# Convolution, top-2 expert routing with capacity, and channel attention

A Trainium2 kernel in Tile, and a series of changes to it. Each change is traced through the code, then its result is given.

The kernel convolves and normalises image patches, stores the token rows in the DRAM tile `xf`, and chooses two of eight experts per token. For each expert `search` bisects a threshold so that at most `cap` tokens stay, and `listing` builds the list of token ids and gates and puts each kept token's row number in `s1f` or `s2f`. `expert` runs two matmul layers on chunks of up to 512 gathered tokens and stores the gated rows in the DRAM tile `yf`, while `tick` interleaves routing steps, most of them for later experts. Afterwards `gather` fetches every token's two rows of `yf` by `slot1` and `slot2`, `total` adds them to the token, and the result feeds a second convolution and a channel attention. The waits that order conflicting accesses between engines and DMAs are generated from the recorded accesses to each tile, in program order.

## The inputs

The reference program's inputs, by name, type and shape:

~~~text
x: float32 [32, 128, 56, 56]
L0_conv_dw_kernel: float32 [128, 1, 7, 7]
L0_conv_dw_bias: float32 [128]
L0_conv_ln_gamma: float32 [128]
L0_conv_ln_beta: float32 [128]
L0_conv_Wg: float32 [128, 8]
L0_conv_bg: float32 [8]
L0_conv_W1: float32 [8, 128, 512]
L0_conv_b1: float32 [8, 512]
L0_conv_W2: float32 [8, 512, 128]
L0_conv_b2: float32 [8, 128]
L0_conv_layer_scale: float32 [128, 1, 1]
L1_conv_conv_w: float32 [64, 128, 3, 3]
L1_conv_bn1_g: float32 [64]
L1_conv_bn1_b: float32 [64]
L1_conv_bn1_m: float32 [64]
L1_conv_bn1_v: float32 [64]
L1_conv_cg1_w: float32 [4, 64, 1, 1]
L1_conv_cg1_b: float32 [4]
L1_conv_cgbn_g: float32 [4]
L1_conv_cgbn_b: float32 [4]
L1_conv_cgbn_m: float32 [4]
L1_conv_cgbn_v: float32 [4]
L1_conv_cg2_w: float32 [64, 4, 1, 1]
L1_conv_cg2_b: float32 [64]
L1_conv_tau: float32 [8, 1, 1]
~~~

## The kernel

This version passes the check below. Parts that the changes do not touch are left out, as marked.

~~~python
from contextlib import ExitStack
import concourse.bass as bass
import concourse.tile as tile
from concourse import mybir
from concourse._compat import with_exitstack
F32 = mybir.dt.float32
I32 = mybir.dt.int32
AF = mybir.ActivationFunctionType
ALU = mybir.AluOpType
AX = mybir.AxisListType
PSUM = bass.MemoryType.PSUM
DRAM = bass.MemoryType.DRAM
C = 128
H = W = 56
RP = 59
XL = 62 * RP + 6
NQ = H * RP
INT0 = 3 * RP + 3
NT = H // 2
E = 8
FF = 512
DD = 64
KF = 29
NPIX = H * W
P8 = 8
NB = H // P8
NP = NB * NB
NCB = NB + 1
PK = P8 * (P8 + 6)
PKS = PK, 6 * (P8 + 6)
CB = 8
BIG = 1.0e30
def interior(ap, h0, nh):
    at = INT0 + h0 * RP
    return ap[:, at : at + nh * RP].rearrange("p (h w) -> p h w", w=RP)[:, :, 0:W]
def rowbc(ap, n):
    return ap.rearrange("(o c) -> o c", o=1).broadcast_to([n, ap.shape[0]])
@with_exitstack
def conv_seq_kernel(ctx: ExitStack, tc: tile.TileContext, t: dict, out: bass.AP, dbg: dict):
    nc = tc.nc
    NI = t["xp"].shape[0]
    HI = NI // 2
    J = HI * NP
    cap = int(1.25 * (NI * NPIX) / E)
    NSLOT = E * cap
    assert NI % 4 == 0 and cap % 4 == 0
    const = ctx.enter_context(tc.tile_pool(name="const", bufs=1))
    route = ctx.enter_context(tc.tile_pool(name="route", bufs=1))
    route2 = ctx.enter_context(tc.tile_pool(name="route2", bufs=1))
    dram = ctx.enter_context(tc.tile_pool(name="dram", bufs=1, space=DRAM))
    banks = tc.tile_pool(name="psum", bufs=8, space=PSUM)
    psum = banks.__enter__()
    def bank(name):
        return psum.tile([128, 512], F32, tag="bank", name=name)
    def load(pool, name, shape, src, eng=None):
        s = pool.tile(shape, F32, name=name, tag=name)
        (eng or nc.sync).dma_start(out=s, in_=src)
        return s
    ident = load(const, "ident", [128, 128], t["ident"])
    ones = const.tile([128, 128], F32, name="ones")
    nc.vector.memset(ones, 1.0)
    eps6 = const.tile([128, 1], F32, name="eps6")
    nc.vector.memset(eps6, 1.0e-6)
    xf = dram.tile([J * 128, C], F32, name="xf")
    yf = dram.tile([NSLOT + 1, C], F32, name="yf")
    xfv = xf.rearrange("(j p) c -> p j c", p=128)
    rkey = tc.tile_pool(name="rkey", bufs=1)
    rk = rkey.__enter__()
    key = rk.tile([128, E, J], F32, name="key")
    firsts = [rk.tile([128, J], F32, name=f"first{r}") for r in (1, 2)]
    w2 = rk.tile([128, J], F32, name="w2")
    TG = 2 * NP
    with tc.tile_pool(name="a1", bufs=1) as a1, tc.tile_pool(name="a2", bufs=2) as a2, tc.tile_pool(
        name="a3", bufs=3
    ) as a3, tc.tile_pool(name="a4", bufs=4) as a4:
        dwbB = load(a1, "dwbB", [128, C], rowbc(t["dw_bias"], 128))
# ... lines 77 to 83 left out
        def conv(g, c0, y):
            xt = a3.tile([PK, CB, 4 * NCB * NB], F32, name="xt")
            nc.sync.dma_start(out=xt, in_=t["x8"][g, c0 // CB])
            wts = [a3.tile([k, CB, P8 * P8], F32, name=f"wt{b}") for b, k in enumerate(PKS)]
            for b in range(2):
                nc.sync.dma_start(out=wts[b], in_=t[f"wt{b}"][c0 // CB])
            xv = xt.rearrange("k c (h n q) -> k c h n q", h=2, n=2)
            for c4 in range(0, CB, 4):
                ps = bank("psa")
                for c in range(4):
                    for b in range(2):
                        for h in range(2):
# ... lines 96 to 101 left out
                            )
                cs = slice(c0 + c4, c0 + c4 + 4)
                nc.vector.tensor_tensor(
                    out=y[:, :, cs],
# ... lines 106 to 109 left out
        def block(g, y, lg, t0, n):
            yb = y[:, t0 : t0 + n, :]
            sd = a4.tile([128, n], F32, name="sd", tag="sd")
            nb = a4.tile([128, n], F32, name="nb", tag="nb")
            made = {}
            def stats():
                st = a2.tile([128, n, 6], F32, name="st", tag="st")
# ... lines 117 to 119 left out
                df = a2.tile([128, n], F32, name="df", tag="df")
                nc.vector.tensor_tensor(out=df, in0=me, in1=mo, op=ALU.subtract)
                nc.vector.tensor_tensor(out=nb, in0=me, in1=mo, op=ALU.add)
                nc.vector.tensor_tensor(out=sd, in0=qe, in1=qo, op=ALU.add)
# ... lines 124 to 132 left out
            def norm():
                for i in range(n):
                    yi = y[:, t0 + i, :]
                    nc.scalar.activation(
                        yi, yi, AF.Identity, scale=sd[:, i : i + 1], bias=nb[:, i : i + 1]
                    )
            def affine():
                for w, op in ((gB, ALU.mult), (bB, ALU.add)):
                    nc.vector.tensor_tensor(
                        out=yb, in0=yb, in1=w.unsqueeze(1).broadcast_to([128, n, C]), op=op
                    )
                nc.scalar.dma_start(out=xfv[:, g * TG + t0 : g * TG + t0 + n, :], in_=yb)
            def across():
                made["yT"] = []
                for i0 in range(0, n, 4):
                    ni = min(4, n - i0)
                    pt = bank("pyt")
                    for i in range(ni):
                        nc.tensor.transpose(pt[:, i * 128 : (i + 1) * 128], y[:, t0 + i0 + i, :], ident)
                    yT = a4.tile([C, 512], F32, name="yT")
                    nc.scalar.activation(
                        yT[:, : ni * 128], pt[:, : ni * 128], AF.Identity, scale=gC, bias=bC
                    )
                    made["yT"].append(yT)
            if n == 16:
                def logits():
# ... lines 159 to 168 left out
                    lq = made["lq"] = a2.tile([128, 512], F32, name="lq")
                    nc.scalar.copy(lq, pq)
                def back():
                    pl = bank("pl")
                    for i in range(4):
                        nc.tensor.transpose(
                            pl[:, i * 128 : (i + 1) * 128], made["lq"][:, i * 128 : (i + 1) * 128], ident
                        )
                    nc.vector.tensor_tensor(
                        out=lg[:, t0 : t0 + n, :].rearrange("p (k i) e -> p i k e", i=4),
                        in0=pl.rearrange("p (i k e) -> p i k e", i=4, k=4)[:, :, :, :E],
                        in1=bgB.unsqueeze(1).unsqueeze(1).broadcast_to([128, 4, 4, E]),
                        op=ALU.add,
                    )
            else:
                def logits():
                    pl = made["pl"] = bank("pl")
                    for i in range(n):
                        nc.tensor.matmul(
                            pl[:, i * E : (i + 1) * E],
                            lhsT=made["yT"][i // 4][:, i % 4 * 128 : (i % 4 + 1) * 128],
                            rhs=wg[:, :E],
                            start=True,
                            stop=True,
                        )
                def back():
                    nc.vector.tensor_tensor(
                        out=lg[:, t0 : t0 + n, :],
                        in0=made["pl"][:, : n * E].rearrange("p (t e) -> p t e", e=E),
                        in1=bgB.unsqueeze(1).broadcast_to([128, n, E]),
                        op=ALU.add,
                    )
            return [stats, norm, across, logits, back, affine]
        def choose(g, lg):
            cut = slice(g * TG, (g + 1) * TG)
            bE = [128, TG, E]
            tops, hots = [], []
            cand = a1.tile(bE, F32, name="cand", tag="cand")
            for r in range(2):
                top = a2.tile([128, TG], F32, name=f"top{r}", tag=f"top{r}")
                first = firsts[r][:, cut]
                hot = a1.tile(bE, F32, name=f"hot{r}", tag=f"hot{r}")
                nc.vector.tensor_reduce(out=top, in_=lg, axis=AX.X, op=ALU.max)
                nc.vector.tensor_tensor(
                    out=cand, in0=lg, in1=top.unsqueeze(2).broadcast_to(bE), op=ALU.is_equal
# ... lines 214 to 216 left out
                )
                nc.vector.tensor_reduce(out=first, in_=cand, axis=AX.X, op=ALU.max)
                nc.vector.tensor_tensor(
                    out=hot, in0=cand, in1=first.unsqueeze(2).broadcast_to(bE), op=ALU.is_equal
                )
                if r == 0:
# ... lines 223 to 229 left out
                    )
                tops.append(top)
                hots.append(hot)
            m1, e1 = tops
            nc.vector.tensor_tensor(out=e1, in0=e1, in1=m1, op=ALU.subtract)
            nc.scalar.activation(e1, e1, AF.Exp)
            nc.vector.tensor_scalar(out=e1, in0=e1, scalar1=1.0, scalar2=None, op0=ALU.min)
# ... lines 237 to 248 left out
        NS = C // CB
        BEHIND = 0, 1, 3, 4, 5, 5
        sizes = [16] * (TG // 16) + ([TG % 16] if TG % 16 else [])
        def plan(g, y):
            lg = a2.tile([128, TG, E], F32, name="lg")
            at = {}
            t0 = 0
            for b, n in enumerate(sizes):
                for i, phase in zip(BEHIND, block(g, y, lg, t0, n)):
                    at.setdefault(b * 3 // 2 + i, []).append(phase)
                t0 += n
            last = max(at)
            at[last + 1] = [lambda: choose(g, lg)]
            return at
        behind = {}
        for g in range(HI // 2):
            y = a2.tile([128, TG, C], F32, name="y")
# ... lines 266 to 276 left out
    banks.__exit__(None, None, None)
    psum_c = tc.tile_pool(name="psum_c", bufs=6, space=PSUM)
    psum = psum_c.__enter__()
    psum_r = tc.tile_pool(name="psum_r", bufs=2, space=PSUM)
    psumr = psum_r.__enter__()
    def rbank(name):
        return psumr.tile([128, 512], F32, tag="rbank", name=name)
    slot1 = route2.tile([128, J], I32, name="slot1")
    slot2 = route2.tile([128, J], I32, name="slot2")
    WV = 128 + J
    U = -(-WV // 128)
    NC = -(-cap // 128)
    I16 = mybir.dt.int16
    with tc.tile_pool(name="b1", bufs=1) as b1, tc.tile_pool(name="b2", bufs=2) as b2, tc.tile_pool(
        name="c1", bufs=1
    ) as c1, tc.tile_pool(name="c2", bufs=2) as c2, tc.tile_pool(name="c4", bufs=4) as c4:
        below = load(b1, "below", [128, 128], t["below"])
        order = load(b1, "order", [128, 5, 128], t["order"])
        m_row, m_col, m_below, m_block, m_half = [order[:, i, :] for i in range(5)]
        reset = load(b1, "reset", [128, J], rowbc(t["reset"], 128))
        lane = load(b1, "lane", [128, 1], t["lane"])
        iota = load(b1, "iota", [128, WV], rowbc(t["iota"], 128))
        W1 = load(c1, "W1", [C, E, FF], t["W1"].rearrange("e c f -> c e f"))
        W2 = c1.tile([C, E, FF // C, C], F32, name="W2")
        for e in range(E):
            nc.sync.dma_start(out=W2[:, e], in_=t["W2"][e].rearrange("(k p) c -> p k c", p=C))
        b1t = load(c1, "b1t", [C, E, FF // C], t["b1"].rearrange("(e k) p -> p e k", e=E))
        b2t = load(c1, "b2t", [128, E * C], rowbc(t["b2"].rearrange("e c -> (e c)"), 128))
        lsB = load(c1, "lsB", [C, C], rowbc(t["layer_scale"], C))
        b2v = b2t.rearrange("p (e c) -> p e c", e=E)
        def scale(e):
            nc.vector.tensor_tensor(
                out=W2[:, e], in0=W2[:, e], in1=lsB.unsqueeze(1).broadcast_to([C, FF // C, C]), op=ALU.mult
            )
            nc.vector.tensor_tensor(out=b2v[:, e], in0=b2v[:, e], in1=lsB, op=ALU.mult)
        zrow = c1.tile([1, C], F32, name="zrow")
        nc.vector.memset(zrow, 0.0)
        nc.sync.dma_start(out=yf[NSLOT : NSLOT + 1, :], in_=zrow)
        blocks = b1.tile([128, U, NC], F32, name="blocks")
        for u in range(U):
            nc.vector.tensor_scalar(
                out=blocks[:, u, :], in0=iota[:, :NC], scalar1=float(-u), scalar2=None, op0=ALU.add
            )
        token = b1.tile([128, WV], F32, name="token")
        nc.vector.tensor_scalar(
            out=token, in0=iota, scalar1=-128.0, scalar2=128.0, op0=ALU.add, op1=ALU.mult
        )
        nc.vector.tensor_scalar(out=token, in0=token, scalar1=lane, scalar2=None, op0=ALU.add)
        thr = b1.tile([128, E], F32, name="thr")
        room = b1.tile([128, E], F32, name="room")
        def search(e0, n):
            es = slice(e0, e0 + n)
            part = b2.tile([128, n], F32, name="part", tag="part")
            trial = b2.tile([128, n], F32, name="trial", tag="trial")
            bank_ = {}
            steps = []
            def count(op, at, e):
                junk = b2.tile([128, J], F32, name="junk", tag="junk")
                nc.vector.tensor_scalar(
                    out=junk,
                    in0=key[:, e, :],
                    scalar1=at,
                    scalar2=None,
                    op0=op,
                    op1=ALU.add,
                    accum_out=part[:, e - e0 : e - e0 + 1],
                )
            def settle(k):
                step = 2.0 ** -k
                nc.vector.tensor_scalar(
                    out=trial, in0=bank_["n"][:, :n], scalar1=float(cap), scalar2=step, op0=ALU.is_ge, op1=ALU.mult
                )
                nc.vector.tensor_tensor(out=thr[:, es], in0=thr[:, es], in1=trial, op=ALU.add)
            def begin(k):
                if k == 1:
                    nc.vector.memset(thr[:, es], 0.5)
                else:
                    settle(k - 1)
                nc.vector.tensor_scalar(
                    out=trial, in0=thr[:, es], scalar1=2.0 ** -k, scalar2=None, op0=ALU.add
                )
                count(ALU.is_ge, trial[:, 0:1], e0)
            def total():
                pn = bank_["n"] = rbank("pn")
                nc.tensor.matmul(pn[:, :n], lhsT=ones, rhs=part, start=True, stop=True)
            for k in range(1, 25):
                steps.append(lambda k=k: begin(k))
                for i in range(1, n):
                    steps.append(lambda i=i: count(ALU.is_ge, trial[:, i : i + 1], e0 + i))
                steps.append(total)
            def greater(i):
                if i == 0:
                    settle(24)
                count(ALU.is_gt, thr[:, e0 + i : e0 + i + 1], e0 + i)
            def rooms():
                nc.vector.tensor_scalar(
                    out=room[:, es], in0=bank_["n"][:, :n], scalar1=-1.0, scalar2=float(cap), op0=ALU.mult, op1=ALU.add
                )
            for i in range(n):
                steps.append(lambda i=i: greater(i))
            return steps + [total, rooms]
        HJ = J // 2
        NQB = J // NB
        onesj = b1.tile([128, J], F32, name="onesj")
        nc.vector.memset(onesj, 1.0)
        s1f = b1.tile([128, J], F32, name="s1f")
        s2f = b1.tile([128, J], F32, name="s2f")
        nc.vector.memset(s1f, float(NSLOT))
        nc.vector.memset(s2f, float(NSLOT))
        def listing(e, ids, gates):
            tie = b2.tile([128, J], F32, name="tie")
            keep = b2.tile([128, J], F32, name="keep")
            incl = b2.tile([128, J], F32, name="incl")
            rank = b1.tile([128, J], F32, name="rank")
            rows = b2.tile([128, NQB], F32, name="rows")
            base = b2.tile([128, NQB], F32, name="base")
            total = b2.tile([128, 1], F32, name="total")
            bank_ = {}
            steps = []
            def masks():
                nc.vector.tensor_scalar(
                    out=tie, in0=key[:, e, :], scalar1=thr[:, e : e + 1], scalar2=None, op0=ALU.is_equal
                )
                nc.vector.tensor_scalar(
                    out=keep, in0=key[:, e, :], scalar1=thr[:, e : e + 1], scalar2=None, op0=ALU.is_gt
                )
            steps.append(masks)
            def along(h):
                cut = slice(h * HJ, (h + 1) * HJ)
                bank_["t"], bank_["u"] = rbank("prt"), rbank("pru")
                nc.tensor.matmul(bank_["t"][:, :HJ], lhsT=m_row, rhs=tie[:, cut], start=True, stop=True)
                nc.tensor.matmul(bank_["u"][:, :HJ], lhsT=m_col, rhs=tie[:, cut], start=True, stop=True)
# ... lines 409 to 421 left out
            for h in range(2):
                steps.append(lambda h=h: along(h))
                steps.append(lambda h=h: along2(h))
            def sums():
                nc.vector.tensor_copy(rows, incl.rearrange("p (q c) -> p q c", c=NB)[:, :, NB - 1])
                nc.vector.tensor_reduce(out=total, in_=rows, axis=AX.X, op=ALU.add)
            def rowsums():
                pb = bank_["b"] = rbank("prb")
                nc.tensor.matmul(pb[:, :NQB], lhsT=m_block, rhs=rows, start=True, stop=True)
                nc.tensor.matmul(pb[:, 128 : 128 + NQB], lhsT=m_below, rhs=rows, start=True, stop=True)
                nc.tensor.matmul(pb[:, 256:257], lhsT=m_half, rhs=total, start=True, stop=True)
            def ranks():
                pb = bank_["b"]
                nc.vector.tensor_copy(total, pb[:, 256:257])
                nc.vector.tensor_tensor_scan(
                    out=base, data0=onesj[:, :NQB], data1=pb[:, :NQB], initial=total, op0=ALU.mult, op1=ALU.add
                )
                nc.vector.tensor_tensor(out=base, in0=pb[:, 128 : 128 + NQB], in1=base, op=ALU.add)
                rv = rank.rearrange("p (q c) -> p q c", c=NB)
                nc.vector.tensor_tensor(
                    out=rv, in0=rv, in1=base.unsqueeze(2).broadcast_to([128, NQB, NB]), op=ALU.add
                )
            def kept():
                nc.vector.scalar_tensor_tensor(
                    out=tie, in0=rank, scalar=room[:, e : e + 1], in1=tie, op0=ALU.is_lt, op1=ALU.mult
                )
                nc.vector.tensor_tensor(out=keep, in0=keep, in1=tie, op=ALU.add)
            def before():
                nc.vector.tensor_tensor_scan(
                    out=incl, data0=onesj, data1=keep, initial=0.0, op0=ALU.mult, op1=ALU.add
                )
            start = b2.tile([128, 4], F32, name="start")
            start_i = b2.tile([128, 1], I32, name="start_i")
            def starts():
                pb = bank_["s"] = rbank("pst")
                nc.tensor.matmul(pb[:, :1], lhsT=below, rhs=incl[:, J - 1 : J], start=True, stop=True)
            def starts2():
                pb = bank_["s"]
                nc.vector.tensor_scalar(
                    out=start[:, 0:1], in0=pb[:, :1], scalar1=float(e * cap - NSLOT), scalar2=None, op0=ALU.add
                )
                nc.vector.tensor_copy(start_i, pb[:, :1])
                nc.vector.tensor_single_scalar(start_i, start_i, 127, op=ALU.bitwise_and)
                nc.vector.tensor_copy(start[:, 1:2], start_i)
                nc.vector.tensor_scalar(
                    out=start[:, 2:3], in0=start[:, 1:2], scalar1=-1.0, scalar2=128.0, op0=ALU.mult, op1=ALU.add
                )
                nc.vector.tensor_tensor(out=start[:, 3:4], in0=pb[:, :1], in1=start[:, 1:2], op=ALU.subtract)
                nc.vector.tensor_scalar(
                    out=start[:, 3:4], in0=start[:, 3:4], scalar1=1.0 / 128, scalar2=None, op0=ALU.mult
                )
            v = [b2.tile([128, WV], I16, name=f"v{i}") for i in range(2)]
            mv = b2.tile([128, WV], I16, name="mv")
            bit = b2.tile([128, WV], I16, name="bit")
            gv = b1.tile([128, U * 128], F32, name="gv")
            def shifts():
                nc.vector.memset(v[0][:, :128], 0.0)
                nc.vector.tensor_tensor(out=incl, in0=incl, in1=keep, op=ALU.subtract)
                nc.vector.tensor_tensor(out=rank, in0=iota[:, :J], in1=incl, op=ALU.subtract)
                nc.vector.scalar_tensor_tensor(
                    out=v[0][:, 128:], in0=rank, scalar=start[:, 2:3], in1=keep, op0=ALU.add, op1=ALU.mult
                )
            def gating():
                nc.vector.memset(gv[:, :128], 0.0)
                nc.vector.tensor_copy(gv[:, 128:WV], w2)
                if WV < U * 128:
                    nc.vector.memset(gv[:, WV:], 0.0)
                nc.vector.tensor_scalar(
                    out=tie, in0=firsts[0], scalar1=float(E - e), scalar2=None, op0=ALU.is_equal
                )
                nc.vector.copy_predicated(gv[:, 128:WV], tie.bitcast(I32), key[:, e, :])
            steps += [sums, rowsums, ranks, kept, before, starts, starts2, shifts, gating]
            def move(k):
                a, b = v[k % 2], v[1 - k % 2]
                d = 1 << k
                nc.vector.tensor_single_scalar(bit, a, d, op=ALU.bitwise_and)
                nc.vector.tensor_scalar(out=bit, in0=bit, scalar1=0.0, scalar2=None, op0=ALU.is_gt)
                nc.vector.tensor_tensor(out=mv, in0=a, in1=bit, op=ALU.mult)
                nc.vector.tensor_tensor(out=b, in0=a, in1=mv, op=ALU.subtract)
                nc.vector.tensor_tensor(
                    out=b[:, : WV - d], in0=b[:, : WV - d], in1=mv[:, d:], op=ALU.add
                )
                nc.vector.copy_predicated(gv[:, : WV - d], bit[:, d:], gv[:, d:WV])
            nbit = (WV - 1).bit_length()
            for k in range(nbit):
                steps.append(lambda k=k: move(k))
            val = b1.tile([128, U * 128], F32, name="val")
            hot = b2.tile([128, U, NC], F32, name="hot")
# ... lines 510 to 524 left out
            def collect():
                pi = bank_["i"] = rbank("pid")
                for at, of in ((0, val), (256, gv)):
                    for u in range(U):
                        nc.tensor.matmul(
                            pi[:, at : at + NC],
                            lhsT=of[:, u * 128 : (u + 1) * 128],
                            rhs=hot[:, u, :],
                            start=(u == 0),
                            stop=(u == U - 1),
                        )
            def done():
                nc.vector.tensor_copy(ids, bank_["i"][:, :NC])
                nc.vector.tensor_copy(gates, bank_["i"][:, 256 : 256 + NC])
            steps += [values, collect, done]
            def slots(r, s):
                if r == 0:
                    nc.vector.scalar_tensor_tensor(
                        out=incl, in0=incl, scalar=start[:, 0:1], in1=keep, op0=ALU.add, op1=ALU.mult
                    )
                nc.vector.scalar_tensor_tensor(
                    out=tie, in0=firsts[r], scalar=float(E - e), in1=incl, op0=ALU.is_equal, op1=ALU.mult
                )
                nc.vector.tensor_tensor(out=s, in0=s, in1=tie, op=ALU.add)
            late = [lambda: slots(0, s1f), lambda: slots(1, s2f)]
            return steps, late
        def fetch(ids, c0):
            ns = min(512, cap - c0 * 128)
            xg = c4.tile([128, 4, C], F32, name="xg")
            xT = c2.tile([C, 512], F32, name="xT")
            pt = bank("pxt")
            for q in range(-(-ns // 128)):
                n = min(128, ns - q * 128)
                nc.gpsimd.indirect_dma_start(
                    out=xg[:n, q, :],
                    out_offset=None,
                    in_=xf,
                    in_offset=bass.IndirectOffsetOnAxis(ap=ids[:n, c0 + q : c0 + q + 1], axis=0),
                )
                nc.tensor.transpose(pt[:, q * 128 : q * 128 + n], xg[:n, q, :], ident[:n, :n])
            nc.vector.tensor_copy(xT[:, :ns], pt[:, :ns])
            return ns, xT
        def spans(ns):
            full = ns // 128
            return ([(128, slice(0, full))] if full else []) + (
                [(ns % 128, slice(full, full + 1))] if ns % 128 else []
            )
        def expert(e, c0, gates, ns, xT, tick, before):
            hT = c2.tile([C, FF // C, 512], F32, name="hT")
            for f in range(FF // C):
                ph = bank("ph")
                nc.tensor.matmul(
                    ph[:, :ns], lhsT=W1[:, e, f * C : (f + 1) * C], rhs=xT[:, :ns], start=True, stop=True
                )
                gelu = nc.scalar.activation(
# ... lines 580 to 586 left out
            for q in range(-(-ns // 128)):
                n = min(128, ns - q * 128)
                for f in range(FF // C):
                    nc.tensor.matmul(
                        py[:n, q * C : (q + 1) * C],
                        lhsT=hT[:, f, q * 128 : q * 128 + n],
                        rhs=W2[:, e, f, :],
                        start=(f == 0),
                        stop=(f == FF // C - 1),
                    )
                if q % 2:
                    tick()
            yo = c4.tile([128, 4, C], F32, name="yo")
            row0 = e * cap + c0 * 128
            for n, q in spans(ns):
                nq = q.stop - q.start
                nc.vector.tensor_tensor(
                    out=yo[:n, q],
                    in0=py[:n, q.start * C : q.stop * C].rearrange("p (q c) -> p q c", c=C),
                    in1=b2v[:n, e : e + 1, :].broadcast_to([n, nq, C]),
                    op=ALU.add,
                )
            def after():
                for q in range(-(-ns // 128)):
                    n = min(128, ns - q * 128)
                    nc.scalar.activation(
                        yo[:n, q], yo[:n, q], AF.Copy, scale=gates[:n, c0 + q : c0 + q + 1]
                    )
                for n, q in spans(ns):
                    at = row0 + q.start * 128
                    nc.sync.dma_start(
                        out=yf[at : at + (q.stop - q.start) * n, :].rearrange("(q p) c -> p q c", p=n),
                        in_=yo[:n, q],
                    )
            return after
        def lists():
            return b2.tile([128, NC], I32, name="ids"), b2.tile([128, NC], F32, name="gates")
        ids, gates = lists()
        first = search(0, 1)
        per = len(first) // E
        for i, s in enumerate(first):
            s()
            if i % per == per - 1 and i // per < E:
                scale(i // per)
        steps, late = listing(0, ids, gates)
        for s in steps:
            s()
        chunks = list(range(0, NC, 4))
        now = fetch(ids, 0)
        left = lambda: None
        pairs = {0: (1, 1), 1: (2, 2), 2: (4, 2), 3: (6, 2)}
        for e in range(E):
            todo = late
            if e in pairs:
                todo = todo + search(*pairs[e])
            if e + 1 < E:
                ids2, gates2 = lists()
                steps, late = listing(e + 1, ids2, gates2)
                todo = todo + steps
            slots_ = len(chunks) * 4 - 6
            state = [0, 0]
            def tick():
                state[0] += 1
                while state[1] < len(todo) and state[1] * slots_ < state[0] * len(todo):
                    todo[state[1]]()
                    state[1] += 1
            for i, c0 in enumerate(chunks):
                if i + 1 < len(chunks):
                    then = fetch(ids, chunks[i + 1])
                elif e + 1 < E:
                    then = fetch(ids2, 0)
                left = expert(e, c0, gates, *now, tick, left)
                now = then
            assert state[1] == len(todo)
            if e + 1 < E:
                ids, gates = ids2, gates2
        left()
        nc.vector.tensor_copy(slot1, s1f)
        nc.vector.tensor_copy(slot2, s2f)
    psum_r.__exit__(None, None, None)
    psum_c.__exit__(None, None, None)
    rkey.__exit__(None, None, None)
    d1 = ctx.enter_context(tc.tile_pool(name="d1", bufs=1))
    d2 = ctx.enter_context(tc.tile_pool(name="d2", bufs=2))
    d3 = ctx.enter_context(tc.tile_pool(name="d3", bufs=3))
    d4 = ctx.enter_context(tc.tile_pool(name="d4", bufs=4))
    ring = ctx.enter_context(tc.tile_pool(name="ring", bufs=6))
    psum = ctx.enter_context(tc.tile_pool(name="psum_d", bufs=5, space=PSUM))
    psumf = ctx.enter_context(tc.tile_pool(name="psum_f", bufs=2, space=PSUM))
    psum1 = ctx.enter_context(tc.tile_pool(name="psum_g", bufs=1, space=PSUM))
    eps5 = d1.tile([128, 1], F32, name="eps5")
    nc.vector.memset(eps5, 1.0e-5)
    def batchnorm(name):
        p = load(d1, name, [128, 5], t[name])
        scale = d1.tile([128, 1], F32, name=name + "_scale")
        shift = d1.tile([128, 1], F32, name=name + "_shift")
        nc.scalar.activation(scale, p[:, 0:1], AF.Sqrt, bias=eps5)
        nc.vector.reciprocal(scale, scale)
        nc.vector.tensor_tensor(out=scale, in0=scale, in1=p[:, 1:2], op=ALU.mult)
        nc.vector.tensor_tensor(out=shift, in0=p[:, 4:5], in1=p[:, 3:4], op=ALU.subtract)
        nc.vector.tensor_tensor(out=shift, in0=shift, in1=scale, op=ALU.mult)
        nc.vector.tensor_tensor(out=shift, in0=shift, in1=p[:, 2:3], op=ALU.add)
        return scale, shift
    cw = load(d1, "cw", [C, 9, DD], t["conv_w"])
    bsc, bsh = batchnorm("bn1")
# ... lines 692 to 699 left out
    rh = load(d1, "rh", [2 * H, 4 * KF], t["rh"])
    ih = load(d1, "ih", [4 * KF, 2 * H], t["ih"])
    iw = load(d1, "iw", [4 * KF, 2 * W], t["iw"])
    NRB = NI // 2 * NB
    rows = {}
    def gather(r):
        if r >= NRB:
            return
        xs = d3.tile([128, NB, C], F32, name="xs")
        nc.sync.dma_start(out=xs, in_=xfv[:, r * NB : (r + 1) * NB, :])
        ys = []
        for s in (slot1, slot2):
            y = d4.tile([128, NB, C], F32, name="y")
            for m in range(NB):
                nc.gpsimd.indirect_dma_start(
                    out=y[:, m, :],
                    out_offset=None,
                    in_=yf,
                    in_offset=bass.IndirectOffsetOnAxis(ap=s[:, r * NB + m : r * NB + m + 1], axis=0),
                )
            ys.append(y)
        rows[r] = xs, ys
    def total(r):
        if r >= NRB:
            return
        xs, ys = rows[r]
        for y in ys:
            nc.vector.tensor_tensor(out=xs, in0=xs, in1=y, op=ALU.add)
    def place(r, xps):
        xs, rb = rows.pop(r)[0], r % NB
        for m0 in range(0, NB, 4):
            nm = min(4, NB - m0)
            pt = bank("pxs")
            for m in range(nm):
                nc.tensor.transpose(pt[:, m * 128 : (m + 1) * 128], xs[:, m0 + m, :], ident)
            pv = pt[:, : nm * 128].rearrange("p (m i r s) -> p i r m s", m=nm, i=2, r=P8)
            for i in range(2):
                px = interior(xps[i], rb * P8, P8)[:, :, m0 * P8 : (m0 + nm) * P8]
                px = px.rearrange("p r (m s) -> p r m s", m=nm)
                nc.vector.tensor_tensor(out=px, in0=px, in1=pv[:, i], op=ALU.add)
    def front(pr, xps, feat):
        for i in range(2):
            nc.sync.dma_start(out=xps[i], in_=t["xp"][pr + i * HI])
        def feed(rb):
            r = pr * NB + rb
            place(r, xps)
            total(r + 1)
            gather(r + 3)
# ... lines 748 to 764 left out
        for g in range(NB):
# ... lines 766 to 768 left out
            pf = psumf.tile([128, 512], F32, name="pf")
# ... lines 770 to 774 left out
    def transform(src, n, m, by, to, copy, more=None):
        M = by.shape[1]
        def turn(i0):
            ni = min(4, n - i0)
            pt = bank("pt")
            for i in range(ni):
                nc.tensor.transpose(pt[:m, i * 128 : (i + 1) * 128], src(i0 + i), ident)
            mid = ring.tile([128, 4, 128], F32, name="mid")
            dve(mid[:m, :ni, :].rearrange("p i c -> p (i c)"), pt[:m, : ni * 128])
            return i0, ni, mid
        def product(i0, ni, mid):
            pm = bank("pm")
            for i in range(ni):
                nc.tensor.matmul(
                    pm[:, i * M : (i + 1) * M], lhsT=mid[:m, i, :], rhs=by, start=True, stop=True
                )
            copy(to(i0, ni), pm[:, : ni * M])
            if more:
                more(i0, ni, mid)
            return ni * M
        turned = []
        for i0 in range(0, n, 4):
            turned.append(turn(i0))
            yield turned[-1][1] * 64
            if len(turned) == 3:
# ... lines 800 to 802 left out
    def back(pr, xps, feat):
        T1 = d1.tile([128, H * K2], F32, name="T1", tag="chan")
        pg = psum1.tile([128, 128], F32, name="pg")
        def gram(j0, nj, F0):
            for j in range(nj):
                nc.tensor.matmul(
                    pg, lhsT=F0[: 2 * W, j, :], rhs=F0[: 2 * W, j, :],
                    start=(j0 + j == 0), stop=(j0 + j == NT - 1),
                )
        yield from transform(
            lambda j: feat[:, j * 2 * W : (j + 1) * 2 * W], NT, 2 * W, rw,
            lambda j, n: T1[:, 2 * j * K2 : 2 * (j + n) * K2], act, gram,
        )
        yield -1
        nrm = d2.tile([128, 1], F32, name="nrm")
        gb = d2.tile([128, 128], F32, name="gb")
        at_ = d2.tile([128, 128], F32, name="at_")
        attn = d2.tile([128, 128], F32, name="attn")
        mx = d2.tile([128, 1], F32, name="mx")
        zs = d2.tile([128, 1], F32, name="zs")
        def weights1():
            nc.vector.scalar_tensor_tensor(
                out=gb, in0=pg, scalar=1.0, in1=ident, op0=ALU.mult, op1=ALU.mult, accum_out=nrm
            )
            nc.scalar.activation(nrm, nrm, AF.Sqrt, scale=float(NPIX), bias=eps6)
            nc.vector.reciprocal(nrm, nrm)
            nc.vector.tensor_scalar(
                out=gb, in0=pg, scalar1=nrm, scalar2=float(NPIX), op0=ALU.mult, op1=ALU.mult
            )
        def weights2():
            pgt = bank("pgt")
            nc.tensor.transpose(pgt[:, :128], gb, ident)
            nc.vector.tensor_scalar(
                out=at_, in0=pgt[:, :128], scalar1=nrm, scalar2=tau, op0=ALU.mult, op1=ALU.mult
            )
            nc.vector.tensor_tensor(out=at_, in0=at_, in1=neg, op=ALU.add)
            nc.vector.tensor_reduce(out=mx, in_=at_, axis=AX.X, op=ALU.max, negate=True)
            nc.scalar.activation(at_, at_, AF.Exp, bias=mx, accum_out=zs)
            nc.vector.reciprocal(zs, zs)
            nc.vector.tensor_scalar(out=at_, in0=at_, scalar1=zs, scalar2=None, op0=ALU.mult)
        def weights3():
            pat = bank("pat")
            nc.tensor.transpose(pat[:, :128], at_, ident)
            nc.vector.tensor_copy(attn, pat[:, :128])
        Q = d1.tile([128, K2, K2], F32, name="Q")
# ... lines 848 to 859 left out
        def attend(g):
            pre = bank("pre")
            pim = bank("pim")
            ftf = feat[:, 8 * g * W : 8 * (g + 1) * W]
            nc.tensor.matmul(pre[:, : 8 * W], lhsT=attn, rhs=ftf, start=True, stop=True)
            nc.tensor.matmul(pim[:, : 8 * W], lhsT=meanw, rhs=ftf, start=True, stop=True)
            sr = d2.tile([128, 8 * W], F32, name="sr")
            nc.scalar.activation(sr, pre[:, : 8 * W], AF.Square)
            nc.scalar.activation(pim[:, : 8 * W], pim[:, : 8 * W], AF.Square)
            nc.vector.tensor_tensor(out=ftf, in0=sr, in1=pim[:, : 8 * W], op=ALU.add)
            return 2 * 8 * W
        def attended(g):
            root = bank("root")
            nc.scalar.activation(root[:, : 8 * W], feat[:, 8 * g * W : 8 * (g + 1) * W], AF.Sqrt)
            for i in range(2):
                oa = ring.tile([128, 8 * W], F32, name="oa", tag="o")
                ov = oa[:DD].rearrange("p (h w) -> p h w", w=W)
                rv = root[i * DD : (i + 1) * DD, : 8 * W].rearrange("p (h w) -> p h w", w=W)
                nc.vector.tensor_tensor(out=ov, in0=rv, in1=interior(xps[i], 8 * g, 8)[:DD], op=ALU.add)
                nc.sync.dma_start(out=out[pr + i * HI, :DD, 8 * g : 8 * g + 8, :], in_=ov)
        cc, cs = Q[:, :KF, :KF], Q[:, :KF, KF:]
        scq, ssq = Q[:, KF:, :KF], Q[:, KF:, KF:]
        X = d1.tile([128, 2, KF, KF], F32, name="X")
        Y = d1.tile([128, 2, KF, KF], F32, name="Y")
# ... lines 884 to 892 left out
        NF = 2 * KF * KF
# ... lines 894 to 901 left out
        c1_ = d1.tile([128, NQ4], F32, name="c1_")
# ... lines 903 to 912 left out
        for k, f0 in enumerate(starts):
            gt = d2.tile([128, NQ4], F32, name="gt")
# ... lines 915 to 927 left out
        T4 = d1.tile([128, K2 * H], F32, name="T4", tag="chan")
# ... lines 929 to 938 left out
        def absolute(at, pm):
            j0, nj = at
            nc.scalar.activation(pm, pm, AF.Abs)
            for i in range(2):
                ob = ring.tile([128, 8 * W], F32, name="ob", tag="o")
# ... lines 944 to 957 left out
    MAIN = 2 * (NT * (64 + 4 * KF) + KF * (64 + 4 * KF)) + NT * 128 + NB * 16 * W + KF * KF
    FRONT = NB * (NB * 64 + 9 * 8 * W)
    LEAD = MAIN // 6
# ... lines 961 to 963 left out
    def pair():
        return (
            [d4.tile([C, XL], F32, name="xp") for i in range(2)],
            d2.tile([128, NPIX], F32, name="feat"),
        )
# ... lines 969 to 990 left out
def constants(np):
# ... lines 992 to 997 left out
    R = np.concatenate([cos, sin], 1)
    alpha = np.tile(np.where((k == 0) | (k == KF - 1), 1.0, 2.0), 2)
# ... lines 1000 to 1022 left out
    return {
# ... lines 1024 to 1030 left out
        "eye2": np.tile(np.eye(DD), (2, 1)).astype(f),
# ... lines 1032 to 1036 left out
def layouts(np, v):
# ... lines 1038 to 1066 left out
    def bn(v, g, b, m, bias):
        return np.tile(np.stack([v, g, b, m, bias], 1), (128 // len(v), 1))
    return {
# ... lines 1070 to 1074 left out
        "reset": np.tile((np.arange(NB) > 0).astype(f), n // 2 * NB),
# ... lines 1076 to 1090 left out
        "cg2_b": np.tile(L1["cg2_b"], 2)[:, None],
        "tau": np.tile(np.repeat(L1["tau"].reshape(8), 8), 2)[:, None],
    }
def kernel(**inputs):
# ... lines 1095 to 1101 left out
    for name, a in {**layouts(_np, inputs), **constants(_np)}.items():
        a = _np.ascontiguousarray(a)
        arrays[f"in_{name}_dram"] = a
        t[name] = nc.dram_tensor(
# ... lines 1106 to 1108 left out
    out = nc.dram_tensor("out_0_dram", shape, F32, kind="ExternalOutput").ap()
# ... lines 1110 to 1114 left out
~~~

## The check

Each version is built for the chip and then run in the instruction-level simulator with its race detector on. The run must end, and the outputs must be finite and agree with the reference within bounds. A version can fail by a data race (a PSUM bank conflict among them), a semaphore race, a deadlock, NaN or inf, wrong values, a read of memory that it has not written, or a refusal by the build. The simulator fills memory that was never written with NaN and refuses most reads of bytes that still belong to an earlier tile. Tile gives a tile its slot at its first write; tiles of one tag take their slots in the order in which the code first writes them, while other ready work may be reordered; a deadlock over slots is found when the kernel is built.

## Change 1, to the kernel above

~~~diff
--- before.py
+++ after.py
@@ -29,6 +29,7 @@
 PK = P8 * (P8 + 6)
 PKS = PK, 6 * (P8 + 6)
 CB = 8
+EARLY = 5
 BIG = 1.0e30
 def interior(ap, h0, nh):
     at = INT0 + h0 * RP
@@ -63,7 +64,9 @@
     nc.vector.memset(eps6, 1.0e-6)
     xf = dram.tile([J * 128, C], F32, name="xf")
     yf = dram.tile([NSLOT + 1, C], F32, name="yf")
+    xe = dram.tile([EARLY * NB * 128, C], F32, name="xe")
     xfv = xf.rearrange("(j p) c -> p j c", p=128)
+    xev = xe.rearrange("(j p) c -> p j c", p=128)
     rkey = tc.tile_pool(name="rkey", bufs=1)
     rk = rkey.__enter__()
     key = rk.tile([128, E, J], F32, name="key")
@@ -283,6 +286,7 @@
         return psumr.tile([128, 512], F32, tag="rbank", name=name)
     slot1 = route2.tile([128, J], I32, name="slot1")
     slot2 = route2.tile([128, J], I32, name="slot2")
+    slot3 = route2.tile([128, EARLY * NB], I32, name="slot3")
     WV = 128 + J
     U = -(-WV // 128)
     NC = -(-cap // 128)
@@ -297,7 +301,8 @@
         lane = load(b1, "lane", [128, 1], t["lane"])
         iota = load(b1, "iota", [128, WV], rowbc(t["iota"], 128))
         W1 = load(c1, "W1", [C, E, FF], t["W1"].rearrange("e c f -> c e f"))
-        W2 = c1.tile([C, E, FF // C, C], F32, name="W2")
+        W2f = c1.tile([C, E, FF], F32, name="W2")
+        W2 = W2f.rearrange("p e (k c) -> p e k c", c=C)
         for e in range(E):
             nc.sync.dma_start(out=W2[:, e], in_=t["W2"][e].rearrange("(k p) c -> p k c", p=C))
         b1t = load(c1, "b1t", [C, E, FF // C], t["b1"].rearrange("(e k) p -> p e k", e=E))
@@ -311,7 +316,7 @@
             nc.vector.tensor_tensor(out=b2v[:, e], in0=b2v[:, e], in1=lsB, op=ALU.mult)
         zrow = c1.tile([1, C], F32, name="zrow")
         nc.vector.memset(zrow, 0.0)
-        nc.sync.dma_start(out=yf[NSLOT : NSLOT + 1, :], in_=zrow)
+        nc.sync.dma_start(out=yf[0:1, :], in_=zrow)
         blocks = b1.tile([128, U, NC], F32, name="blocks")
         for u in range(U):
             nc.vector.tensor_scalar(
@@ -381,8 +386,8 @@
         nc.vector.memset(onesj, 1.0)
         s1f = b1.tile([128, J], F32, name="s1f")
         s2f = b1.tile([128, J], F32, name="s2f")
-        nc.vector.memset(s1f, float(NSLOT))
-        nc.vector.memset(s2f, float(NSLOT))
+        nc.vector.memset(s1f, 0.0)
+        nc.vector.memset(s2f, 0.0)
         def listing(e, ids, gates):
             tie = b2.tile([128, J], F32, name="tie")
             keep = b2.tile([128, J], F32, name="keep")
@@ -458,7 +463,7 @@
             def starts2():
                 pb = bank_["s"]
                 nc.vector.tensor_scalar(
-                    out=start[:, 0:1], in0=pb[:, :1], scalar1=float(e * cap - NSLOT), scalar2=None, op0=ALU.add
+                    out=start[:, 0:1], in0=pb[:, :1], scalar1=float(e * cap + 1), scalar2=None, op0=ALU.add
                 )
                 nc.vector.tensor_copy(start_i, pb[:, :1])
                 nc.vector.tensor_single_scalar(start_i, start_i, 127, op=ALU.bitwise_and)
@@ -597,7 +602,7 @@
                 if q % 2:
                     tick()
             yo = c4.tile([128, 4, C], F32, name="yo")
-            row0 = e * cap + c0 * 128
+            row0 = 1 + e * cap + c0 * 128
             for n, q in spans(ns):
                 nq = q.stop - q.start
                 nc.vector.tensor_tensor(
@@ -621,6 +626,55 @@
             return after
         def lists():
             return b2.tile([128, NC], I32, name="ids"), b2.tile([128, NC], F32, name="gates")
+        def early():
+            last = 1 + (E - 1) * cap
+            EJ = EARLY * NB
+            idx = [b1.tile([128, EJ], I32, name=f"idx{r}") for r in range(2)]
+            spare = [
+                [w[:, 2 * i : 2 * i + 2].rearrange(f"p e {d} -> p (e {d})")[:, : NB * C] for i in range(3)]
+                for w, d in ((W1, "f"), (W2f, "f"))
+            ]
+            def indices():
+                part = b1.tile([128, EJ], F32, name="part_e")
+                rest = b1.tile([128, EJ], F32, name="rest")
+                nc.vector.tensor_tensor(out=rest, in0=s1f[:, :EJ], in1=s2f[:, :EJ], op=ALU.add)
+                for s, i in zip((s1f, s2f), idx):
+                    nc.vector.scalar_tensor_tensor(
+                        out=part, in0=s[:, :EJ], scalar=float(last), in1=s[:, :EJ], op0=ALU.is_lt, op1=ALU.mult
+                    )
+                    nc.vector.tensor_copy(i, part)
+                    nc.vector.tensor_tensor(out=rest, in0=rest, in1=part, op=ALU.subtract)
+                nc.vector.tensor_copy(slot3, rest)
+            def begin(rb):
+                nc.sync.dma_start(
+                    out=spare[rb % 2][0].rearrange("p (m c) -> p m c", c=C), in_=xfv[:, rb * NB : (rb + 1) * NB, :]
+                )
+            def rows_(rb, r, ms):
+                for m in ms:
+                    nc.gpsimd.indirect_dma_start(
+                        out=spare[rb % 2][1 + r][:, m * C : (m + 1) * C],
+                        out_offset=None,
+                        in_=yf[:last, :],
+                        in_offset=bass.IndirectOffsetOnAxis(
+                            ap=idx[r][:, rb * NB + m : rb * NB + m + 1], axis=0
+                        ),
+                    )
+            def sums(rb):
+                xs, *ys = spare[rb % 2]
+                for y in ys:
+                    nc.vector.tensor_tensor(out=xs, in0=xs, in1=y, op=ALU.add)
+                nc.sync.dma_start(
+                    out=xev[:, rb * NB : (rb + 1) * NB, :], in_=xs.rearrange("p (m c) -> p m c", c=C)
+                )
+            steps = [indices]
+            for rb in range(EARLY):
+                steps.append(lambda rb=rb: begin(rb))
+                for r in range(2):
+                    for ms in (range(4), range(4, NB)):
+                        steps.append(lambda rb=rb, r=r, ms=ms: rows_(rb, r, ms))
+                    if r == 0 and rb > 0:
+                        steps.append(lambda rb=rb: sums(rb - 1))
+            return steps + [lambda: None, lambda: None, lambda: sums(EARLY - 1)]
         ids, gates = lists()
         first = search(0, 1)
         per = len(first) // E
~~~

The change moves the zero row of `yf` to row 0, shifts slots and expert rows up by one, views `W2f` as `W2`, and defines `early`, `xe` and `slot3` without calling `early`. Two things are to be checked: whether `s1f` and `s2f` name the `yf` rows that `expert` and `zrow` write, and whether nothing depends on `xe` or `slot3` while `early` stays uncalled.

`starts2` now sets `start[:, 0:1]` to `pb` plus `e * cap + 1`, and `slots` adds to it the count of earlier kept tokens in `incl`. The sum, masked by `keep` and `firsts[r]`, is added to `s1f` or `s2f`, which begin at 0.0. Entry i of expert `e` thus gets the value `1 + e * cap + i`. `expert` stores entry i at `row0` plus its place in the chunk, which is also `1 + e * cap + i`. Over eight experts these are rows 1 to `8 * cap`, or `NSLOT`, the last of `NSLOT + 1` rows. A dropped choice stays at 0, and row 0 is written by `zrow` alone.

`xe` is written only in `sums` and `slot3` only in `indices`, both inside `early`, which no line calls. `gather` still reads `xfv`, `slot1` and `slot2`. A tile takes its slot at its first write, so `slot3` takes none, and nothing waits on these two. Element [p, e, k, c] of the view `W2` lies at `e * 512 + k * 128 + c` of its partition, where the loads, `scale` and the matmuls all look for it.

Verdict: it passes the check.

Result: the version passed the check.

## Change 2, on top of change 1

~~~diff
--- before.py
+++ after.py
@@ -693,6 +693,11 @@
             todo = late
             if e in pairs:
                 todo = todo + search(*pairs[e])
+            if e == E - 1:
+                for s in late + [left]:
+                    s()
+                left = lambda: None
+                todo = early()
             if e + 1 < E:
                 ids2, gates2 = lists()
                 steps, late = listing(e + 1, ids2, gates2)
@@ -760,9 +765,9 @@
         if r >= NRB:
             return
         xs = d3.tile([128, NB, C], F32, name="xs")
-        nc.sync.dma_start(out=xs, in_=xfv[:, r * NB : (r + 1) * NB, :])
+        nc.sync.dma_start(out=xs, in_=(xev if r < EARLY else xfv)[:, r * NB : (r + 1) * NB, :])
         ys = []
-        for s in (slot1, slot2):
+        for s in (slot3,) if r < EARLY else (slot1, slot2):
             y = d4.tile([128, NB, C], F32, name="y")
             for m in range(NB):
                 nc.gpsimd.indirect_dma_start(
~~~

The change runs `late` and `left` before the last expert, interleaves the steps of `early` with it, and makes `gather` read `xev` and `slot3` for the first `EARLY` row blocks. Two things are to be checked: whether `s1f`, `s2f` and the `yf` rows below `last` are complete in program order before `early` reads them, and whether `xe` plus `slot3` counts each token's two expert rows exactly once.

At `e == E - 1`, `late` holds expert 7's two `slots` calls; those of experts 0 to 6 headed `todo` in their own iterations, each closed by `assert state[1] == len(todo)`. Running `late` completes `s1f` and `s2f` before `indices`, the first step of `early`. Up to here every `expert` call but the first is handed the preceding chunk's store as `before`, and the one still in `left`, expert 6's last, is called here. Rows 0 to `7 * cap`, all those below `last`, precede the gathers in program order, and the recorded accesses to `yf` make the gathers wait. Expert 7 stores from row `last` upward and reads weight index 7, while `spare` covers indices 0 to 5.

`indices` puts a value below `last` into `idx`, otherwise 0, and `rest` keeps what `idx` lost. A token's two choices are different experts, so at most one lies in expert 7's range, and `slot3` is that row or 0. Row 0 holds `zrow`. `sums` adds the two `idx` rows to the token and stores `xe`; `total` adds the `slot3` row. Each expert row enters once, and blocks from 5 on use `slot1` and `slot2`.

Verdict: it passes the check.

Result: the version passed the check.

## Change 3, on top of change 2

~~~diff
--- before.py
+++ after.py
@@ -316,7 +316,7 @@
             nc.vector.tensor_tensor(out=b2v[:, e], in0=b2v[:, e], in1=lsB, op=ALU.mult)
         zrow = c1.tile([1, C], F32, name="zrow")
         nc.vector.memset(zrow, 0.0)
-        nc.sync.dma_start(out=yf[0:1, :], in_=zrow)
+        nc.sync.dma_start(out=yf[NSLOT : NSLOT + 1, :], in_=zrow)
         blocks = b1.tile([128, U, NC], F32, name="blocks")
         for u in range(U):
             nc.vector.tensor_scalar(
@@ -386,8 +386,8 @@
         nc.vector.memset(onesj, 1.0)
         s1f = b1.tile([128, J], F32, name="s1f")
         s2f = b1.tile([128, J], F32, name="s2f")
-        nc.vector.memset(s1f, 0.0)
-        nc.vector.memset(s2f, 0.0)
+        nc.vector.memset(s1f, float(NSLOT))
+        nc.vector.memset(s2f, float(NSLOT))
         def listing(e, ids, gates):
             tie = b2.tile([128, J], F32, name="tie")
             keep = b2.tile([128, J], F32, name="keep")
~~~

The change stores `zrow` at row `NSLOT` of `yf` instead of row 0, and starts `s1f` and `s2f` at `NSLOT` instead of zero. Two things are to be checked: whether the sums that `slots` leaves in `s1f` and `s2f` name the rows that `expert` stores, and whether the row that `idx` and `slot3` name for a masked choice holds zeros when it is gathered.

`starts2` still sets `start[:, 0:1]` to `pb` plus `e * cap + 1`, and `slots` adds the masked result to a base that is now `NSLOT`. Entry i of expert `e` ends at `NSLOT + 1 + e * cap + i`, past the last row of `yf`, while `expert` stores it at `1 + e * cap + i`. No kept choice names its row, and a masked choice stays at `NSLOT`.

`indices` compares these values with `last`, which is `1 + 7 * cap`. `NSLOT` is `8 * cap` and `cap` is a multiple of 4, so every value is at least `last`, `ALU.is_lt` gives 0 everywhere, and both `idx` tiles are zero throughout. `rows_` then fetches row 0 for all 128 partitions. `zrow` goes to `NSLOT` and the experts store rows 1 to `NSLOT`, so row 0 was never written. The first gather of `early` moves 128 rows of NaN.

Two further faults come later: expert 7's last row, `1 + 7 * cap + cap - 1`, overwrites `zrow`, and `slot3` and, for kept choices, `slot1` and `slot2` point outside `yf`, but they are read only in `gather`, after the expert loop.

Verdict: it produces NaN or inf.

Result: the version produced NaN or inf.

~~~text
NonfiniteError: yf_76 has 16384 nan elements, 100% of the runs that the gather moves
~~~
